# Attention output turn staged in PSUM bank 5 instead of SBUF, and an earlier first gate/up weight split on the Pool queue

A Trainium2 kernel in raw Bass, reviewed for correctness before it was run.

## The reference

~~~python
import numpy as np
import jax
import jax.numpy as jnp
def _softmax(x, axis=-1):
    return jax.nn.softmax(x, axis=axis)
def _gelu(x):
    return jax.nn.gelu(x, approximate=True)
def _silu(x):
    return jax.nn.silu(x)
def _sigmoid(x):
    return jax.nn.sigmoid(x)
def _layernorm(x, axis=-1, eps=1e-05):
    m = jnp.mean(x, axis=axis, keepdims=True)
    v = jnp.var(x, axis=axis, keepdims=True)
    return (x - m) / jnp.sqrt(v + eps)
def _scatter_add(tgt, idx, src, axis=0):
    return tgt.at[idx].add(src)
def _segment_sum(src, seg, n):
    return jax.ops.segment_sum(src, seg, n)
kernel_name = 'mk_flamingo_gated_d1_seqx_r4_cf50c5'
def setup_inputs(seed: int=0):
    np.random.seed(seed)
    _w = jnp.asarray
    def _rec_inputs():
        import jax
        import jax.numpy as jnp
        _rk = jax.random.key(seed)
        x = 7.22e-05 + 1 * jax.random.normal(jax.random.fold_in(_rk, 1), (8, 256, 512), jnp.float32)
        _lenS = 256 - jax.random.randint(jax.random.fold_in(_rk, 7), (8,), 0, max(1, 256 // 4) + 1, jnp.int32)
        _lenS2 = 256 - jax.random.randint(jax.random.fold_in(_rk, 8), (8,), 0, max(1, 256 // 4) + 1, jnp.int32)
        _ctx_2048P = jax.random.normal(jax.random.fold_in(_rk, 11), (8, 16, 512), jnp.float32)
        _ctx_2048c = jax.random.dirichlet(jax.random.fold_in(_rk, 511), 0.3 * jnp.ones((16,), jnp.float32), (8, 256))
        _ctx_2048t = jnp.einsum('bsk,bkd->bsd', _ctx_2048c, _ctx_2048P)
        _ctx_2048t = _ctx_2048t * jax.lax.rsqrt(jnp.mean(jnp.square(_ctx_2048t)) + 1e-12) * 0.953939
        ctx_2048 = 4.13588e-05 + 0.999923 * (_ctx_2048t + 0.3 * jax.random.normal(jax.random.fold_in(_rk, 611), (8, 256, 512), jnp.float32))
        _g = jax.random.normal(jax.random.fold_in(_rk, 9001), (2, 1), jnp.float32)
        _g = jnp.sign(_g) * jnp.maximum(jnp.abs(_g), 1.0) + (_g == 0) * 1.0
        g_xattn = _g[0]
        g_ffn = _g[1]
        return (x, ctx_2048, g_xattn, g_ffn)
    x, ctx_2048, g_xattn, g_ffn = _rec_inputs()
    def _L0_xattn_setup():
        import jax, jax.numpy as jnp
        import numpy as np
        import math
        EMBED = 512
        HEADS = 32
        GROUPS = 8
        GROUP_HEADS = HEADS // GROUPS
        HEAD_DIM = EMBED // HEADS
        B, S = (4, 256)
        key = jax.random.key(seed)
        ks = jax.random.split(key, 8)
        sc = 0.02
        return {'q': jax.random.normal(ks[0], (B, S, EMBED), jnp.float32), 'k': jax.random.normal(ks[1], (B, S, EMBED), jnp.float32), 'v': jax.random.normal(ks[2], (B, S, EMBED), jnp.float32), 'Wq': jax.random.normal(ks[3], (EMBED, EMBED), jnp.float32) * sc, 'Wk': jax.random.normal(ks[4], (GROUPS * HEAD_DIM, EMBED), jnp.float32) * sc, 'Wv': jax.random.normal(ks[5], (GROUPS * HEAD_DIM, EMBED), jnp.float32) * sc, 'Wfc': jax.random.normal(ks[6], (EMBED, EMBED), jnp.float32) * sc, 'bfc': jnp.zeros((EMBED,), jnp.float32)}
    _L0_xattn_all = _L0_xattn_setup()
    _L0_xattn_in = {k: v for k, v in _L0_xattn_all.items() if k in ('Wq', 'Wk', 'Wv', 'Wfc', 'bfc')}
    del _L0_xattn_all
    def _L0_ffn_setup():
        import jax, jax.numpy as jnp
        import numpy as np
        HIDDEN = 512
        INTER = 2048
        MOE_INTER = 256
        N_ROUTED = 8
        NUM_LOCAL = 8
        TOP_K = 2
        B, S = (4, 512)
        def _mlp(x, gw, uw, dw):
            g = x @ gw.T
            u = x @ uw.T
            return g * jax.nn.sigmoid(g) * u @ dw.T
        key = jax.random.key(seed)
        ks = jax.random.split(key, 8)
        std = 0.02
        return {'hidden_states': jax.random.normal(ks[0], (B, S, HIDDEN), jnp.float32), 'router_weight': jax.random.normal(ks[1], (N_ROUTED, HIDDEN), jnp.float32) * std, 'sh_gate': jax.random.normal(ks[2], (INTER, HIDDEN), jnp.float32) * std, 'sh_up': jax.random.normal(ks[3], (INTER, HIDDEN), jnp.float32) * std, 'sh_down': jax.random.normal(ks[4], (HIDDEN, INTER), jnp.float32) * std, 'r_gate': jax.random.normal(ks[5], (MOE_INTER, HIDDEN), jnp.float32) * std, 'r_up': jax.random.normal(ks[6], (MOE_INTER, HIDDEN), jnp.float32) * std, 'r_down': jax.random.normal(ks[7], (HIDDEN, MOE_INTER), jnp.float32) * std}
    _L0_ffn_all = _L0_ffn_setup()
    _L0_ffn_in = {k: v for k, v in _L0_ffn_all.items() if k in ('router_weight', 'sh_gate', 'sh_up', 'sh_down', 'r_gate', 'r_up', 'r_down')}
    del _L0_ffn_all
    return {'x': x, 'ctx_2048': ctx_2048, 'g_xattn': g_xattn, 'g_ffn': g_ffn, 'L0_xattn_Wq': _L0_xattn_in['Wq'], 'L0_xattn_Wk': _L0_xattn_in['Wk'], 'L0_xattn_Wv': _L0_xattn_in['Wv'], 'L0_xattn_Wfc': _L0_xattn_in['Wfc'], 'L0_xattn_bfc': _L0_xattn_in['bfc'], 'L0_ffn_router_weight': _L0_ffn_in['router_weight'], 'L0_ffn_sh_gate': _L0_ffn_in['sh_gate'], 'L0_ffn_sh_up': _L0_ffn_in['sh_up'], 'L0_ffn_sh_down': _L0_ffn_in['sh_down'], 'L0_ffn_r_gate': _L0_ffn_in['r_gate'], 'L0_ffn_r_up': _L0_ffn_in['r_up'], 'L0_ffn_r_down': _L0_ffn_in['r_down']}
def reference(x, ctx_2048, g_xattn, g_ffn, L0_xattn_Wq, L0_xattn_Wk, L0_xattn_Wv, L0_xattn_Wfc, L0_xattn_bfc, L0_ffn_router_weight, L0_ffn_sh_gate, L0_ffn_sh_up, L0_ffn_sh_down, L0_ffn_r_gate, L0_ffn_r_up, L0_ffn_r_down):
    import jax
    import jax.numpy as jnp
    def _L0_xattn_ref(q, k, v, Wq, Wk, Wv, Wfc, bfc):
        import jax, jax.numpy as jnp
        import numpy as np
        import math
        EMBED = 512
        HEADS = 32
        GROUPS = 8
        GROUP_HEADS = HEADS // GROUPS
        HEAD_DIM = EMBED // HEADS
        B, S = (4, 256)
        N, S_, _ = q.shape
        qh = (q @ Wq.T).reshape(N, S_, HEADS, HEAD_DIM).transpose(0, 2, 1, 3)
        kh = (k @ Wk.T).reshape(N, S_, GROUPS, HEAD_DIM).transpose(0, 2, 1, 3)
        vh = (v @ Wv.T).reshape(N, S_, GROUPS, HEAD_DIM).transpose(0, 2, 1, 3)
        kh = jnp.repeat(kh, GROUP_HEADS, axis=1)
        vh = jnp.repeat(vh, GROUP_HEADS, axis=1)
        score = jnp.einsum('bhqd,bhkd->bhqk', qh, kh) / math.sqrt(HEAD_DIM)
        attn = jax.nn.softmax(score, axis=-1)
        out = jnp.einsum('bhqk,bhkd->bhqd', attn, vh)
        out = out.transpose(0, 2, 1, 3).reshape(N, S_, EMBED)
        return out @ Wfc.T + bfc
    def _L0_ffn_ref(hidden_states, router_weight, sh_gate, sh_up, sh_down, r_gate, r_up, r_down):
        import jax, jax.numpy as jnp
        import numpy as np
        HIDDEN = 512
        INTER = 2048
        MOE_INTER = 256
        N_ROUTED = 8
        NUM_LOCAL = 8
        TOP_K = 2
        B, S = (4, 512)
        def _mlp(x, gw, uw, dw):
            g = x @ gw.T
            u = x @ uw.T
            return g * jax.nn.sigmoid(g) * u @ dw.T
        Bsz, Seq, H = hidden_states.shape
        x = hidden_states.reshape(-1, H)
        logits = x.astype(jnp.float32) @ router_weight.astype(jnp.float32).T
        topk_vals, topk_idx = jax.lax.top_k(logits, TOP_K)
        topk_w = jax.nn.softmax(topk_vals, axis=-1)
        slot_mask = (topk_idx < NUM_LOCAL).astype(topk_w.dtype)
        comb_w = jnp.sum(topk_w * slot_mask, axis=-1).astype(x.dtype)
        shared = _mlp(x, sh_gate, sh_up, sh_down)
        routed = _mlp(x, r_gate, r_up, r_down) * comb_w[:, None]
        return (shared + routed).reshape(Bsz, Seq, H)
    x = x + jnp.tanh(g_xattn[0]) * _L0_xattn_ref(_layernorm(x, axis=-1), ctx_2048, ctx_2048, L0_xattn_Wq, L0_xattn_Wk, L0_xattn_Wv, L0_xattn_Wfc, L0_xattn_bfc)
    x = x + jnp.tanh(g_ffn[0]) * _L0_ffn_ref(_layernorm(x, axis=-1), L0_ffn_router_weight, L0_ffn_sh_gate, L0_ffn_sh_up, L0_ffn_sh_down, L0_ffn_r_gate, L0_ffn_r_up, L0_ffn_r_down)
    return x
_drawn_inputs = setup_inputs
def setup_inputs(seed=0):
    import zlib
    import numpy as np
    out = dict(_drawn_inputs(seed))
    spreads = {'L0_xattn_bfc': (0.0, 0.1)}
    factors = {'L0_xattn_Wq': 8.0, 'L0_xattn_Wk': 8.0, 'L0_ffn_router_weight': 8.0}
    for name, (base, spread) in spreads.items():
        noise = np.random.default_rng([zlib.crc32(name.encode()), seed]).standard_normal(out[name].shape)
        drawn = base * np.exp(spread * noise) if base else spread * noise
        out[name] = jnp.asarray(drawn.astype(out[name].dtype))
    for name, factor in factors.items():
        out[name] = (out[name] * factor).astype(out[name].dtype)
    return out
~~~

## The kernel before

This version passed the check below.

Parts that the change does not touch are left out, as marked.

~~~python
import numpy as np
import concourse.bass as bass
from concourse import mybir
from contextlib import ExitStack
B, S, D = 8, 256, 512
HEADS, GROUPS, DH = 32, 8, 16
SHARED, ROUTED, EXPERTS = 2048, 256, 8
P = 128
T = B * S
DC = D // P
BLOCK = 2 * S
BLOCKS = T // BLOCK
TILES = BLOCK // P
HC = P // DH
CHUNKS = HEADS // HC
STEPS = 2 * CHUNKS
RH = HEADS // GROUPS
KV = GROUPS * DH
UNITS = 8
CONSTS = 1
SM = 3 * DH
MROW = SM
ST = MROW + 1
ROWS = P // 2
VW = 32
FBLOCKS = (SHARED + ROUTED) // P
PAIRS = FBLOCKS // 2
HALVES = 2
HTILES = T // P // HALVES
HTOK = T // HALVES
EPS = 1e-5
S1, S2, S3, S4, A11, A12, A22, A21 = range(8)
B22, B11, B21, T1, T2, T3, T4 = range(7)
TERMS = {1: (A11, B11), 2: (A12, B21), 3: (S4, B22), 4: (A22, T4), 5: (S1, T1), 6: (S2, T2), 7: (S3, T3)}
SLOT = 2 * P
def build(nc, x, ctxT, wq, wk, wv, wfc, bfc, g_x, g_f, w_gu, w_dn, w_r, out):
    f32, f32r = mybir.dt.float32, mybir.dt.float32r
    ALU, ACT, AX = mybir.AluOpType, mybir.ActivationFunctionType, mybir.AxisListType
    q_scr = nc.dram_tensor("q_scr", (BLOCKS, CHUNKS, P, 2, BLOCK), f32, kind="Internal").ap()
    k_scr = nc.dram_tensor("k_scr", (BLOCKS, P, 2, BLOCK), f32, kind="Internal").ap()
    kl_scr = nc.dram_tensor("kl_scr", (BLOCKS, P, BLOCK), f32, kind="Internal").ap()
    with ExitStack() as ctx:
        def sem(name):
            return ctx.enter_context(nc.semaphore(name))
        def sb(name, shape, dt=f32, where=ctx):
            return where.enter_context(nc.sbuf_tensor(name, shape, dt))
# ... lines 47 to 67 left out
        wkv_l = sb("wkv_l", [P, 2, DC, KV], f32r, att)
        xnT_h = sb("xnT_h", [P, DC, BLOCK], f32r, att)
        xnT_l = sb("xnT_l", [P, DC, BLOCK], f32r, att)
        cx_h = sb("cx_h", [P, 2, BLOCK], f32r, att)
        cx_l = sb("cx_l", [P, 2, BLOCK], f32r, att)
        cx_raw = sb("cx_raw", [P, 2, BLOCK], f32, att)
        kx_h = sb("kx_h", [P, BLOCK], f32r, att)
        kx_l = sb("kx_l", [P, BLOCK], f32r, att)
        q_st = sb("q_st", [P, CHUNKS, RH, S], f32r, att)
        k_st = sb("k_st", [P, 2, CHUNKS, S], f32r, att)
        vT = sb("vT", [P, BLOCK], f32, att)
        first_cx = ExitStack()
        cx_more = sb("cx_more", [P, 2, BLOCK], f32, first_cx)
        first_cx.close()
        aT_h0 = sb("aT_h0", [P, DC, S], f32r, att)
        aT_l0 = sb("aT_l0", [P, DC, S], f32r, att)
        wfc_h = sb("wfc_h", [P, DC, D], f32r, att)
        wfc_l = sb("wfc_l", [P, DC, D], f32r, att)
        early = ExitStack()
        wfc_raw = sb("wfc_raw", [P, DC * D], f32, early)
        early.close()
        aT_h1 = sb("aT_h1", [P, DC, S], f32r, att)
        aT_l1 = sb("aT_l1", [P, DC, S], f32r, att)
        qx_h = sb("qx_h", [P, 2, BLOCK], f32r, att)
        qx_l = sb("qx_l", [P, 2, BLOCK], f32r, att)
        probs = sb("probs", [P, 4, RH, S], f32, att)
        vals = sb("vals", [P, 2, S // P, GROUPS, VW], f32, att)
        oB = sb("oB", [P, 2 * S // VW, VW], f32, att)
        oN = sb("oN", [P, S // VW, 2 * DH], f32, att)
        aT = sb("aT", [P, 2, S], f32, att)
        tbias = sb("tbias", [P, D], f32, att)
        mcol = sb("mcol", [P, 2, 16], f32, att)
        mT = sb("mT", [16, P], f32r, att)
        rden = sb("rden", [P, 16], f32, att)
        att.close()
        def cx_at(tb, c):
            return cx_more[:, c - 2, :] if isinstance(tb, int) and tb < 2 and c >= 2 else cx_raw[:, c % 2, :]
        a_split = {True: (aT_h0, aT_h1), False: (aT_l0, aT_l1)}
        pflat = probs[:, :, :, :].rearrange("p a r s -> p (a r s)")
        wq_raw, wkv_raw = pflat[:, 0:DC * D], pflat[:, DC * D:DC * D + 2 * DC * KV]
        x7_h = sb("x7_h", [P, 7, 2, BLOCK], f32r)
        x7_l = sb("x7_l", [P, 7, 2, BLOCK], f32r)
        r1 = sb("r1", [P, BLOCK])
        raw1 = sb("raw1", [P, 8, SLOT])
        w_h1 = sb("w_h1", [P, 7, SLOT], f32r)
        w_l1 = sb("w_l1", [P, 7, SLOT], f32r)
        u2 = sb("u2", [P, BLOCK])
        u3 = sb("u3", [P, BLOCK])
        s0 = sb("s0", [P, BLOCK])
        c22 = sb("c22", [P, BLOCK])
        c12 = sb("c12", [P, BLOCK])
        hT_h = sb("hT_h", [P, 2, HTOK], f32r)
        hT_l = sb("hT_l", [P, 2, HTOK], f32r)
        dnraw = sb("dnraw", [P, 2, D])
        dn_h = sb("dn_h", [P, 2, D], f32r)
        dn_l = sb("dn_l", [P, 2, D], f32r)
        xs1 = sb("xs1", [P, TILES - 1, 8, SLOT])
        logT = sb("logT", [P, BLOCK])
        strips = sb("strips", [P, TILES, EXPERTS])
        lg = sb("lg", [P, 3, TILES, EXPERTS])
        top = sb("top", [P, HTILES, EXPERTS])
        comb = sb("comb", [P, 5, HTILES])
        raw, w_h, w_l = (raw0, raw1), (w_h0, w_h1), (w_l0, w_l1)
        twin = [ctx.enter_context(nc.psum_tensor(f"twin{i}", [P, 1024], f32)) for i in range(2)]
        bank = [twin[i // 2][:, i % 2 * 512:(i % 2 + 1) * 512] for i in range(4)]
        bank += [ctx.enter_context(nc.psum_tensor(f"bank{i}", [P, 512], f32)) for i in range(4, 8)]
        STB, OTB, PJ = bank[2:4], bank[4], bank[6:8]
        Y = bank[4:8]
        hid = bank[3], bank[2]
        in_x = [sem(f"in_x{i}") for i in range(BLOCKS)]
        in_tile = [sem(f"in_tile{j}") for j in range(TILES)]
        in_wkv, in_wq, in_wfc, in_vectors = sem("in_wkv"), sem("in_wq"), sem("in_wfc"), sem("in_vectors")
        in_cx, in_cx0 = [sem("in_cx0"), sem("in_cx1")], [sem("in_cx2"), sem("in_cx3")]
        in_gu = [sem("in_gu0"), sem("in_gu1")]
        in_dn = [sem("in_dn0"), sem("in_dn1")]
        q_wr = [sem(f"q_wr{c}") for c in range(CHUNKS)]
        k_wr, kl_wr = sem("k_wr"), sem("kl_wr")
        q_rd = [sem(f"q_rd{c}") for c in range(CHUNKS)]
        k_rd = [sem("k_rd0"), sem("k_rd1")]
        m_rd = sem("m_rd")
        stored = sem("stored")
        consts, ident_ok, wq_ok, wkv_ok, wfc_ok = sem("consts"), sem("ident_ok"), sem("wq_ok"), sem("wkv_ok"), sem("wfc_ok")
        w_hi, wq_hi, warm = sem("w_hi"), sem("wq_hi"), sem("warm")
        gate_ok, tb_ok, pool_waits = sem("gate_ok"), sem("tb_ok"), sem("pool_waits")
        ln1_stats, ln1_var, var_ok, rs_ok, nm_ok, neg_ok = (sem("ln1_stats"), sem("ln1_var"), sem("var_ok"), sem("rs_ok"),
                                                               sem("nm_ok"), sem("neg_ok"))
        cx_hi, cx_split, cx_used = sem("cx_hi"), sem("cx_split"), sem("cx_used")
        xn_ok, x_tr, x_hi, x_lo, xb_ok = sem("xn_ok"), sem("x_tr"), sem("x_hi"), sem("x_lo"), sem("xb_ok")
        q_pr, q_hi, q_lo = sem("q_pr"), sem("q_hi"), sem("q_lo")
        k_pr, k_hi, k_lo = sem("k_pr"), sem("k_hi"), sem("k_lo")
        v_cp, vt_tr, vt_cp = sem("v_cp"), sem("vt_tr"), sem("vt_cp")
        f_mm, f_add, ln2_stats, ln2_var = sem("f_mm"), sem("f_add"), sem("ln2_stats"), sem("ln2_var")
        sm_full, st_full, max_ok = [sem("sm_full0"), sem("sm_full1")], [sem("st_full0"), sem("st_full1")], sem("max_ok")
        mt_tr, mt_cp = sem("mt_tr"), sem("mt_cp")
        exp_ok, pv_ok = sem("exp_ok"), sem("pv_ok")
        ob_ok, rden_ok, norm_ok, at_ok, a_hi, a_lo = (sem("ob_ok"), sem("rden_ok"), sem("norm_ok"), sem("at_ok"),
                                                      sem("a_hi"), sem("a_lo"))
        rs2_ok, nm2_ok = sem("rs2_ok"), sem("nm2_ok")
        xn2_ok, x2_tr, x2_cp, t_ok, x7_hi, x7_ok = (sem("xn2_ok"), sem("x2_tr"), sem("x2_cp"), sem("t_ok"), sem("x7_hi"),
# ... lines 167 to 176 left out
        LOTS = (0, TILES, (BLOCKS - 1) * TILES, BLOCKS * TILES)
# ... lines 178 to 196 left out
        def blocks(eng, body):
            body(0, True, False)
            with eng.Fori(1, BLOCKS - 1) as t:
                body(t, False, False)
            body(BLOCKS - 1, False, True)
        def pairs(eng, body):
            for half in range(HALVES):
# ... lines 204 to 208 left out
        LAST_BANK = (4, 5, 6, 7, 1, 0, 4, 5)
        LAST_ADDED = ((0, 1, 5, 4, 6, 7, 2, 3), tuple(range(HTILES)))
# ... lines 211 to 213 left out
        def _(sp):
# ... lines 215 to 283 left out
            read_k(0, 0)
            read_q(0, 0, 0, 0, True)
            read_q(0, 0, 1, 0, True)
            load_cx(1, 2)
            load_cx(1, 3)
            read_q(0, 0, 2, 0, True)
            sp.dma_start(wfc_raw[:, :], wfc).then_inc(in_wfc, 16)
            put_max(0, 0)
# ... lines 292 to 332 left out
            def pair(half, m):
                M = PAIRS * half + m
# ... lines 335 to 356 left out
        def _(pool):
# ... lines 358 to 370 left out
            g.memset(power[:, :], -0.5)
            g.memset(vals[:, :, :, :, DH:VW], 1.0).then_inc(order, 1)
            pool.wait_ge(order, 2)
            def deviations(lot):
# ... lines 375 to 426 left out
            N = STEPS * BLOCKS
# ... lines 428 to 467 left out
            def block_sums(G, f, after):
# ... lines 469 to 478 left out
                g.tensor_tensor(w[:, S2, :], w[:, S1, :], w[:, A11, :], ALU.subtract).then_inc(sums, 1)
                pool.wait_ge(sums, 4 * G + 3)
                g.tensor_tensor(w[:, S4, :], w[:, A12, :], w[:, S2, :], ALU.subtract).then_inc(sums, 1)
            def split_gu(G, f):
                if is_at(G, 1):
                    pool.wait_ge(st_full[0], UNITS // 2 * N)
                    pool.wait_ge(st_full[1], UNITS // 2 * N)
                if not (isinstance(G, int) and G < 2):
                    pool.wait_ge(full[3], G - 1)
                pool.wait_ge(sums, 4 * G + 4)
                pool.sem_inc(pool_waits)
                g.tensor_copy(w_h[f][:, :, :], raw[f][:, 0:7, :]).then_inc(gu_hi, 1)
                pool.wait_ge(gu_hi, G + 1)
                for part in (slice(0, 2), slice(2, 4), slice(4, 6), slice(6, 7)):
                    last = g.tensor_tensor(w_l[f][:, part, :], raw[f][:, part, :], w_h[f][:, part, :].bitcast(f32),
                                           ALU.subtract)
                last.then_inc(gu_ok, 1)
            def split_dn(G, f, M):
                pool.wait_ge(in_dn[f], 16 * M + 16)
                if not is_at(M, 0):
                    pool.wait_ge(y_full, HTILES * M)
                pool.sem_inc(pool_waits)
                g.tensor_copy(dn_h[:, f, :], dnraw[:, f, :]).then_inc(dn_hi, 1)
                pool.wait_ge(dn_hi, G + 1)
                g.tensor_tensor(dn_l[:, f, :], dnraw[:, f, :], dn_h[:, f, :].bitcast(f32), ALU.subtract).then_inc(dn_ok, 1)
            roots2(0, 0, HTILES)
            block_sums(0, 0, False)
            for j in range(TILES):
                differences(j)
                split_x(j)
            split_gu(0, 0)
            block_sums(1, 1, False)
            def pair(half, m):
                M = PAIRS * half + m
                at_end = half == HALVES - 1 and is_at(m, PAIRS - 1)
                after_turn = half == 1 and is_at(m, 0)
                split_gu(2 * M + 1, 1)
                if after_turn:
                    pool.wait_ge(x7_ok, TILES + 1 + 2 * 7)
                if not at_end:
                    block_sums(2 * M + 2, 0, True)
                if after_turn:
                    split_gu(2 * M + 2, 0)
                for f in range(2):
                    split_dn(2 * M + f, f, M)
                if not at_end:
                    if not after_turn:
                        split_gu(2 * M + 2, 0)
                    block_sums(2 * M + 3, 1, True)
                if half == 0 and is_at(m, 0):
                    roots2(1, HTILES, 2 * HTILES)
                    means2(HTILES, 2 * HTILES)
            pairs(pool, pair)
        @block.scalar
        def _(act):
            def copy(out, in_):
                return nc.scalar.activation(out, in_, ACT.Copy)
            def normalise(lot, i, to):
# ... lines 537 to 545 left out
            def cx_high(tb, c):
# ... lines 547 to 550 left out
                if not (isinstance(tb, int) and tb == 0 and c < 2):
                    act.wait_ge(cx_used, DC * tb + c - 1)
                copy(cx_h[:, c % 2, :], cx_at(tb, c)).then_inc(cx_hi, 1)
            def x_high(tb, j):
                act.wait_ge(x_tr, TILES * tb + j + 1)
                if not (isinstance(tb, int) and tb == 0):
                    act.wait_ge(q_pr, CHUNKS * tb)
                copy(xnT_h[:, :, j * P:(j + 1) * P],
                     x_bank(tb, j)[:, :].rearrange("p (c q) -> p c q", c=DC)).then_inc(x_hi, 1)
            def q_high(tb, oc):
# ... lines 561 to 564 left out
                else:
                    act.wait_ge(q_wr[(oc + 2) % 4], 32 * (tb + 1) if oc >= 2 else 32 * tb)
                copy(qx_h[:, oc % 2, :], q_bank(tb, oc)[:, :]).then_inc(q_hi, 1)
            def k_high(tb):
                act.wait_ge(k_pr, tb + 1)
                if not (isinstance(tb, int) and tb == 0):
                    act.wait_ge(k_wr, 32 * tb)
                    act.wait_ge(kl_wr, 16 * tb)
                copy(kx_h[:, :], PJ[0][:, :]).then_inc(k_hi, 1)
            def v_copy(tb):
                act.wait_ge(cx_used, DC * (tb + 1))
                if not (isinstance(tb, int) and tb == 0):
                    act.wait_ge(vt_tr, 2 * tb)
                copy(vT[:, :], PJ[1][:, :]).then_inc(v_cp, 1)
            def vt_copy(tb, bb):
                act.wait_ge(vt_tr, 2 * tb + bb + 1)
                if not (isinstance(tb, int) and tb == 0):
                    act.wait_ge(pv_ok, 4 * (STEPS * (tb - 1) + CHUNKS * (bb + 1)))
                copy(vals[:, bb, :, :, 0:DH],
                     PJ[(bb + 1) % 2][:, 0:S].rearrange("p (k g d) -> p k g d", k=S // P, g=GROUPS)).then_inc(vt_cp, 1)
            def m_copy(n):
                act.wait_ge(mt_tr, n + 1)
                if not (isinstance(n, int) and n == 0):
                    act.wait_ge(m_rd, 32 * n)
                nc.scalar.activation(mT[:, :], OTB[0:16, 0:P], ACT.Copy, scale=-1.0).then_inc(mt_cp, 1)
            def wfc_high(half):
                act.wait_ge(in_wfc, 16)
                w = slice(half * DC * D // 2, (half + 1) * DC * D // 2)
                copy(wfc_h[:, :, :].rearrange("p c n -> p (c n)")[:, w], wfc_raw[:, w]).then_inc(w_hi, 1)
            act.wait_ge(in_wkv, 32)
            copy(wkv_h[:, :, :, :].rearrange("p a c n -> p (a c n)"), wkv_raw).then_inc(w_hi, 1)
            cx_high(0, 0)
            xn_tile(0, 0)
# ... lines 598 to 623 left out
            nc.scalar.activation(tgx[:, :], gates[:, 0:1], ACT.Tanh).then_inc(gate_ok, 1)
            nc.scalar.activation(tgf[:, :], gates[:, 1:2], ACT.Tanh).then_inc(gate_ok, 1)
            for c in range(2):
                q_high(0, c)
                first_q(c)
                cx_high(1, c)
            q_high(0, 2)
            first_q(2)
            vt_copy(0, 0)
            vt_copy(0, 1)
            q_high(0, 3)
            first_q(3)
            act.wait_ge(wq_ok, 2)
            act.wait_ge(wkv_ok, 1)
            cx_high(1, 2)
            cx_high(1, 3)
            m_copy(0)
            wfc_high(0)
            wfc_high(1)
            k_high(1)
            v_copy(1)
            def a_high(n, c, bb, batch):
                act.wait_ge(at_ok, n + 1)
                if isinstance(n, int) and n == 0:
                    act.wait_ge(cx_split, 2 * DC)
                if not (isinstance(batch, int) and batch < 2):
                    act.wait_ge(f_mm, 2 * (batch - 1))
                copy(a_split[True][bb][:, c, :], aT[:, c % 2, :]).then_inc(a_hi, 1)
            def x2_tile(half, k):
                if k == 0:
                    act.wait_ge(nm2_ok, half + 1)
                    act.wait_ge(x_tr, T // P)
                if half:
                    act.wait_ge(x2_tr, HTILES + k - 3)
                elif k >= 2:
                    act.wait_ge(x2_tr, k - 1)
                if half and k == 0:
                    act.wait_ge(x7_ok, TILES)
                normalise(1, tile_at(half, k), xn_slot(half, k)).then_inc(xn2_ok, 1)
            def x2_copy(half, k, source):
                act.wait_ge(x2_tr, HTILES * half + k + 1)
                if half == 0 and k >= 4:
                    act.wait_ge(x7_ok, k // 2 - 1)
                to = slot_of(half, k // 2) if half else staged(k // 2)
                lot = to[:, 0:2, :] if k % 2 else to[:, 1 + B11:2 + B21, :]
                copy(lot.rearrange("p a k -> p (a k)"), source[:, :]).then_inc(x2_cp, 1)
            def body(t, first, last):
                nx = t + 1
                for s in range(STEPS):
                    n = STEPS * t + s
                    for u in range(UNITS):
                        kt, half, e = u // 4, u // 2 % 2, u % 2
                        p = 2 * kt + e
                        act.wait_ge(st_full[e], UNITS // 2 * n + u // 2 + 1)
                        if half == 0 and not (first and s == 0):
# ... lines 679 to 728 left out
            def high(G, M, f, run):
                act.wait_ge(hid_ok[run], G + 1)
                if f == 0 and run == 0:
                    if is_at(M, 0):
                        act.wait_ge(f_mm, T // P)
                    else:
                        act.wait_ge(y_full, HTILES * M)
                copy(hT_h[:, f, run * BLOCK:(run + 1) * BLOCK], hid[run][:, :]).then_inc(h_hi[run], 1)
            def quad(G, M, f, prior, turn):
                act.wait_ge(full[1], G + 1)
                if not is_at(G, 0):
                    act.wait_ge(u3_ok, G)
                copy(r1[:, :], bank[0][:, :]).then_inc(r1_ok, 1)
                if is_at(G, 0):
                    a_high(STEPS * BLOCKS - 1, CHUNKS - 1, 1, B - 1)
# ... lines 744 to 762 left out
            def x7_first_high():
                act.wait_ge(t_ok, 8 * TILES)
                act.wait_ge(full[3], FBLOCKS)
                hi = x7_h[:, :, :, :].rearrange("p a c q -> p (a c) q")[:, :, 0:P]
                copy(hi, xs0[:, 1:8, :].rearrange("p a (c q) -> p (a c) q", c=2)).then_inc(x7_hi, 1)
            def x7_rest_high(b, c):
                copy(x7_h[:, b, c, P:].rearrange("p (j q) -> p j q", q=P),
                     xs1[:, :, 1 + b, c * P:(c + 1) * P]).then_inc(x7_hi, 1)
            def pair(half, m):
                M = PAIRS * half + m
                turn = half == 0 and is_at(m, PAIRS - 1)
                quad(2 * M, M, 0, not is_at(m, 0), turn)
                quad(2 * M + 1, M, 1, True, turn)
                if is_at(m, 0):
                    act.wait_ge(comb_ok, 5 * half + 1)
# ... lines 778 to 787 left out
        def _(dve):
            v = nc.vector
            def low(out, psum, high):
                return v.tensor_tensor(out, psum, high.bitcast(f32), ALU.subtract)
            def aggregate(lot, i, done):
                v.bn_aggr(mv[:, lot, i, :], stats[:, i, :]).then_inc(done, 1)
            def x_low(tb, j):
                dve.wait_ge(x_hi, TILES * tb + j + 1)
                sl = slice(j * P, (j + 1) * P)
                low(xnT_l[:, :, sl], x_bank(tb, j)[:, :].rearrange("p (c q) -> p c q", c=DC),
                    xnT_h[:, :, sl]).then_inc(x_lo, 1)
            def q_low(tb, oc):
                dve.wait_ge(q_hi, CHUNKS * tb + oc + 1)
                low(qx_l[:, oc % 2, :], q_bank(tb, oc)[:, :], qx_h[:, oc % 2, :]).then_inc(q_lo, 1)
            def k_low(tb):
                dve.wait_ge(k_hi, tb + 1)
                low(kx_l[:, :], PJ[0][:, :], kx_h[:, :]).then_inc(k_lo, 1)
            def maxima(n, w, par):
                qt, half = w // 2, w % 2
# ... lines 807 to 842 left out
            def cx_low(c):
                dve.wait_ge(cx_hi, c + 1)
                if c >= 2:
                    dve.wait_ge(cx_used, c - 1)
                low(cx_l[:, c % 2, :], cx_at(0, c), cx_h[:, c % 2, :]).then_inc(cx_split, 1)
            def wq_low(half):
                dve.wait_ge(wq_hi, half + 1)
                w = slice(half * DC * D // 2, (half + 1) * DC * D // 2)
                low(wq_l[:, :, :].rearrange("p c n -> p (c n)")[:, w], wq_raw[:, w],
                    wq_h[:, :, :].rearrange("p c n -> p (c n)")[:, w]).then_inc(wq_ok, 1)
            v.memset(k_st[:, :, :, :].bitcast(f32), 1.0).then_inc(consts, 1)
# ... lines 854 to 876 left out
            for i in range(TILES, TILES + 2):
                tile_stats(i)
            v.memset(wr[:, :, :], 0.0).then_inc(wr_ok, 1)
            dve.wait_ge(in_vectors, 64)
            dve.wait_ge(wr_ok, 1)
            v.tensor_copy(wr[:, :, 0:EXPERTS], wr_raw[:, :].rearrange("p (c e) -> p c e", c=DC)).then_inc(wr_ok, 1)
            q_low(0, 0)
            dve.wait_ge(gate_ok, 2)
            v.tensor_scalar(tbias[:, :], tbias[:, :], tgx[:, :], None, ALU.mult).then_inc(tb_ok, 1)
            for i in range(TILES + 2, 2 * TILES):
                tile_stats(i)
            q_low(0, 1)
            dve.wait_ge(in_x[2], 16)
            for i in range(2 * TILES, 3 * TILES):
                if i == 2 * TILES + 2:
                    q_low(0, 2)
                tile_stats(i)
            aggregates(1)
            aggregates(2)
            for w in range(UNITS // 2):
                maxima(0, w, 0)
                if w == 0:
                    q_low(0, 3)
            for w in range(UNITS // 2):
                maxima(1, w, 1)
            def a_low(n, c, bb):
                dve.wait_ge(a_hi, n + 1)
                low(a_split[False][bb][:, c, :], aT[:, c % 2, :], a_split[True][bb][:, c, :]).then_inc(a_lo, 1)
            def norm2_rows(lot, a, b):
                dve.wait_ge(rs2_ok, lot + 1)
                v.scalar_tensor_tensor(nmr[:, 1, a:b], mv[:, 1, a:b, 0], -1.0, rstd[:, 1, a:b],
                                       ALU.mult, ALU.mult).then_inc(nm2_ok, 1)
            def o_turn(n):
                dve.wait_ge(pv_ok, 4 * n + 4)
                v.transpose(oB[:, :, :].rearrange("p b w -> p (b w)"), OTB[:, :]).then_inc(ob_ok, 1)
            def inverse(n):
                dve.wait_ge(ob_ok, n + 1)
                v.reciprocal(rden[:, :], oB[:, :, DH]).then_inc(rden_ok, 1)
            def divide(n, c):
                dve.wait_ge(rden_ok, n + 1)
                inv = rden[:, :].rearrange("p (g b) -> p g b", g=2).unsqueeze(3).to_broadcast([P, 2, S // VW, DH])
                v.tensor_tensor(oN[:, :, :].rearrange("p b (g d) -> p g b d", g=2),
                                oB[:, :, 0:DH].rearrange("p (g b) d -> p g b d", g=2), inv, ALU.mult).then_inc(norm_ok, 1)
                dve.wait_ge(norm_ok, n + 1)
                if not (isinstance(n, int) and n < 2):
                    dve.wait_ge(a_lo, n - 1)
                v.transpose(aT[:, c % 2, :], oN[:, :, :].rearrange("p b w -> p (b w)")).then_inc(at_ok, 1)
            def body(t, first, last):
                nx = t + 1
                for s in range(STEPS):
                    n = STEPS * t + s
                    prev = not (first and s == 0)
                    for u in range(UNITS):
                        if u % 2 == 0 and (not last or s + 2 < STEPS):
                            maxima(n + 2, u // 2, s % 2)
                        if first and (s, u) == (0, 0):
                            k_low(nx)
                        if not last and (s, u) in ((1, 0), (2, 0)):
                            x_low(nx, 2 * s - 1)
                        if first and s in (0, 2, 3, 4) and u == 6:
                            dve.wait_ge(in_x[BLOCKS - 1], 16)
                            tile_stats(T // P - TILES + max(s - 1, 0))
                        if first and s == 5 and u == 0:
                            aggregates(BLOCKS - 1)
                        if prev:
                            if u == 1:
                                o_turn(n - 1)
                            if u == 2:
                                inverse(n - 1)
                            if u == 3:
                                divide(n - 1, (s - 1) % CHUNKS)
                            if u == 7:
                                if first and s == 5:
                                    dve.wait_ge(wfc_ok, 2)
# ... lines 951 to 985 left out
            N = STEPS * BLOCKS
# ... lines 987 to 1045 left out
            def quad(half, m, f):
                M = PAIRS * half + m
                G = 2 * M + f
# ... lines 1049 to 1066 left out
                if after_turn:
                    accumulate(0, M - 1, 6, bank[LAST_BANK[6]], True)
                if f == 0 and not is_at(m, 0):
                    for j in range(HTILES):
                        accumulate(half, M - 1, j, Y[j % 4], False)
                        if j == 3 and is_at(m, PAIRS - 1):
                            weights(half)
# ... lines 1074 to 1085 left out
                if after_turn:
                    for j in (7, 2, 3):
                        accumulate(0, M - 1, j, bank[LAST_BANK[j]], True)
                dve.wait_ge(full[4], G + 1)
                add(bank[3][:, :], bank[3], u3).then_inc(c21_ok, 1)
# ... lines 1091 to 1116 left out
            def pair(half, m):
                M = PAIRS * half + m
# ... lines 1119 to 1124 left out
                if is_at(m, PAIRS - 1):
                    h_low(2 * M + 1, 1, 1)
                    if half == 0:
                        for j in (0, 1):
                            accumulate(half, M, j, bank[LAST_BANK[j]], True)
                        x7_first_low()
                        for i in range(len(X7_ORDER)):
                            if i < 2:
                                accumulate(half, M, 5 - i, bank[LAST_BANK[5 - i]], True)
                            for c in range(2):
                                x7_rest_low(i, c)
                            if X7_ORDER[i] == T1:
                                second_sum(2 * M + 2)
                    else:
                        for j in range(HTILES):
                            accumulate(half, M, j, bank[LAST_BANK[j]], True)
            pairs(dve, pair)
        @block.tensor
        def _(pe):
            mm = nc.tensor.matmul
            N = STEPS * BLOCKS
            def three(out, a_h, a_l, b_h, b_l, start, stop, onto=False):
                mm(out, a_h, b_l, start=start, stop=False, skip_group_check=onto)
                mm(out, a_l, b_h, start=False, stop=False, skip_group_check=onto)
                return mm(out, a_h, b_h, start=False, stop=stop, skip_group_check=onto)
            def tr(out, in_):
                return nc.tensor.transpose(out, in_, ident[:, :])
# ... lines 1152 to 1177 left out
            def f_part(t, bb, qt, c):
                if qt == 0:
                    pe.wait_ge(a_lo, STEPS * t + CHUNKS * bb + c + 1)
                w = slice(qt * P, (qt + 1) * P)
                a_h, a_l = a_split[True][bb], a_split[False][bb]
                last = three(f_bank(t, bb, qt)[:, :], a_h[:, c, w], a_l[:, c, w], wfc_h[:, c, :], wfc_l[:, c, :],
                             c == 0, c == DC - 1)
                if c == DC - 1:
                    last.then_inc(f_mm, 1)
            def sm_pair(n, s, v, bb, c):
# ... lines 1188 to 1193 left out
                for j in range(2):
                    for e in range(2):
                        rows = slice(e * ROWS, e * ROWS + SM)
                        last = mm(sm_twin(n, v)[:, e * 2 * S + j * S:e * 2 * S + (j + 1) * S],
                                  q_st[rows, c, 2 * half + j, qt * P:(qt + 1) * P], k_st[rows, bb, c, :],
                                  start=True, stop=True)
                        if j == 1:
                            last.then_inc(sm_full[e], 1)
            def st_pair(n, v, bb, c):
# ... lines 1203 to 1207 left out
                for e in range(2):
                    rows = slice(e * ROWS, e * ROWS + ST)
                    mm(STB[e][:, :], k_st[rows, bb, c, kt * P:(kt + 1) * P], q_st[rows, c, 2 * half:2 * half + 2, :],
                       start=True, stop=True).then_inc(st_full[e], 1)
            def pv_unit(n, p, bb, c):
                kt, g2 = p // 2, p % 2
                pe.wait_ge(exp_ok, UNITS * n + 4 * kt + 4)
                if p == 0 and not (isinstance(n, int) and n == 0):
                    pe.wait_ge(ob_ok, n)
                for r in range(RH):
                    last = mm(OTB[32 * r:32 * r + VW, g2 * S:(g2 + 1) * S], vals[:, bb, kt, 2 * c + g2, :],
                              probs[:, p, r, :], start=p == 0, stop=kt == 1, skip_group_check=True)
                last.then_inc(pv_ok, 1)
            def mt_job(n, par):
                pe.wait_ge(max_ok, UNITS * n + UNITS)
                if not (isinstance(n, int) and n < 2):
                    pe.wait_ge(ob_ok, n - 1)
                tr(OTB[0:16, 0:P], mcol[:, par, :]).then_inc(mt_tr, 1)
            def x2_job(half, k, to):
                pe.wait_ge(xn2_ok, HTILES * half + k + 1)
# ... lines 1228 to 1230 left out
            def keep_warm(count):
                for _ in range(count):
                    last = mm(bank[5][:, :], k_st[:, 0, 0, 0:P], k_st[:, 0, 0:2, :], start=True, stop=True)
                return last
            def bridge(count):
                for _ in range(count):
                    mm(bank[5][:, :], wq_h[:, 0, 0:P], wq_h[:, 0, :], start=True, stop=True)
            pe.wait_ge(consts, CONSTS)
            keep_warm(24)
# ... lines 1240 to 1482 left out
            for p in (2, 3):
                pv_unit(N - 1, p, 1, CHUNKS - 1)
            def product(k, f, to, onto, turned=False):
                a, b = TERMS[k]
                if turned:
# ... lines 1488 to 1498 left out
            def down_bank(M, j):
                if is_at(M, 0) and j < 4:
                    pe.wait_ge(f_add, T // P)
                    pe.wait_ge(ob_ok, N)
                elif is_at(M, PAIRS) and j < 4:
                    pe.wait_ge(acc_ok, HTILES * PAIRS)
# ... lines 1505 to 1543 left out
            def logits(half):
                pe.wait_ge(wr_ok, 2)
                if half == 1:
# ... lines 1547 to 1549 left out
                    for c in range(2):
                        w = slice(c * P, (c + 1) * P)
                        for strip, (at, chunk) in enumerate(strips_of):
                            mm(bank[4][32 * strip:32 * strip + 32, 0:P], wr[:, chunk + c, :], xs0[:, at, w],
                               start=c == 0, stop=c == 1, skip_group_check=True)
                        for strip, (at, chunk) in enumerate(strips_of):
                            last = mm(bank[4][32 * strip:32 * strip + 32, P:BLOCK], wr[:, chunk + c, :], xs1[:, :, at, w],
                                      start=False, stop=c == 1, skip_group_check=True)
                    last.then_inc(lg_mm, 1)
                    return
                pe.wait_ge(ob_ok, N)
                for c in range(2):
                    for part in (x7_l, x7_h):
# ... lines 1563 to 1575 left out
            def quad(half, m, f):
                M = PAIRS * half + m
                G = 2 * M + f
# ... lines 1579 to 1585 left out
                if turned:
                    pe.wait_ge(acc_ok, HTILES * M - 5)
                product(1, f, bank[0], False, turned)
                if not opening:
                    pe.wait_ge(u3_ok, G)
                if turned:
                    pe.wait_ge(acc_ok, HTILES * M - 4)
                product(6, f, bank[1], False, turned)
                pe.wait_ge(r1_ok, G + 1)
                product(2, f, bank[0], True, turned)
                pe.wait_ge(u2_ok, G + 1)
                product(7, f, bank[1], True, turned)
                if opening:
                    for qt in range(2):
# ... lines 1600 to 1614 left out
                else:
                    pe.wait_ge(h_lo[1], G)
                product(5, f, bank[2], False, turned)
                if half == 0 and is_at(m, PAIRS - 1) and f == 0:
                    pe.wait_ge(acc_ok, HTILES * M)
                    for k in range(4):
                        x2_job(1, k, Y[k])
                if not opening:
                    pe.wait_ge(h_lo[0], G)
                product(4, f, bank[3], False, turned)
                pe.wait_ge(c22_ok, G + 1)
                product(3, f, bank[2], True, turned)
# ... lines 1627 to 1641 left out
_OUT = (B, S, D)
def kernel(**inputs):
# ... lines 1644 to 1670 left out
    args = {k: nc.dram_tensor(k, v.shape, mybir.dt.from_np(v.dtype), kind="ExternalInput").ap()
            for k, v in arrays.items()}
    out = nc.dram_tensor("out", (T, D), mybir.dt.float32, kind="ExternalOutput").ap()
# ... lines 1674 to 1677 left out
~~~

## The change

The 32x32-turned attention output `oB` and the normalised, re-turned tile `aT` move out of SBUF into PSUM bank 5. `aT` shares the first 256 columns of that bank and loses its second buffer. `divide` and `a_low` then have only one SBUF tensor input each, and ScalarE reads `aT` from its nearer memory. On Pool, `split_gu(0, 0)` runs before the four `differences`/`split_x` tiles, so the first feed-forward weights are ready sooner.

~~~diff
--- before.py
+++ after.py
@@ -91,11 +91,9 @@
         qx_h = sb("qx_h", [P, 2, BLOCK], f32r, att)
         qx_l = sb("qx_l", [P, 2, BLOCK], f32r, att)
         probs = sb("probs", [P, 4, RH, S], f32, att)
         vals = sb("vals", [P, 2, S // P, GROUPS, VW], f32, att)
-        oB = sb("oB", [P, 2 * S // VW, VW], f32, att)
         oN = sb("oN", [P, S // VW, 2 * DH], f32, att)
-        aT = sb("aT", [P, 2, S], f32, att)
         tbias = sb("tbias", [P, D], f32, att)
         mcol = sb("mcol", [P, 2, 16], f32, att)
         mT = sb("mT", [16, P], f32r, att)
         rden = sb("rden", [P, 16], f32, att)
@@ -131,8 +129,10 @@
         twin = [ctx.enter_context(nc.psum_tensor(f"twin{i}", [P, 1024], f32)) for i in range(2)]
         bank = [twin[i // 2][:, i % 2 * 512:(i % 2 + 1) * 512] for i in range(4)]
         bank += [ctx.enter_context(nc.psum_tensor(f"bank{i}", [P, 512], f32)) for i in range(4, 8)]
         STB, OTB, PJ = bank[2:4], bank[4], bank[6:8]
+        oB = bank[5][:, :].rearrange("p (b w) -> p b w", w=VW)
+        aT = bank[5][:, 0:S]
         Y = bank[4:8]
         hid = bank[3], bank[2]
         in_x = [sem(f"in_x{i}") for i in range(BLOCKS)]
         in_tile = [sem(f"in_tile{j}") for j in range(TILES)]
@@ -502,12 +502,12 @@
                 pool.wait_ge(dn_hi, G + 1)
                 g.tensor_tensor(dn_l[:, f, :], dnraw[:, f, :], dn_h[:, f, :].bitcast(f32), ALU.subtract).then_inc(dn_ok, 1)
             roots2(0, 0, HTILES)
             block_sums(0, 0, False)
+            split_gu(0, 0)
             for j in range(TILES):
                 differences(j)
                 split_x(j)
-            split_gu(0, 0)
             block_sums(1, 1, False)
             def pair(half, m):
                 M = PAIRS * half + m
                 at_end = half == HALVES - 1 and is_at(m, PAIRS - 1)
@@ -647,9 +647,9 @@
                 if isinstance(n, int) and n == 0:
                     act.wait_ge(cx_split, 2 * DC)
                 if not (isinstance(batch, int) and batch < 2):
                     act.wait_ge(f_mm, 2 * (batch - 1))
-                copy(a_split[True][bb][:, c, :], aT[:, c % 2, :]).then_inc(a_hi, 1)
+                copy(a_split[True][bb][:, c, :], aT).then_inc(a_hi, 1)
             def x2_tile(half, k):
                 if k == 0:
                     act.wait_ge(nm2_ok, half + 1)
                     act.wait_ge(x_tr, T // P)
@@ -900,16 +900,16 @@
             for w in range(UNITS // 2):
                 maxima(1, w, 1)
             def a_low(n, c, bb):
                 dve.wait_ge(a_hi, n + 1)
-                low(a_split[False][bb][:, c, :], aT[:, c % 2, :], a_split[True][bb][:, c, :]).then_inc(a_lo, 1)
+                low(a_split[False][bb][:, c, :], aT, a_split[True][bb][:, c, :]).then_inc(a_lo, 1)
             def norm2_rows(lot, a, b):
                 dve.wait_ge(rs2_ok, lot + 1)
                 v.scalar_tensor_tensor(nmr[:, 1, a:b], mv[:, 1, a:b, 0], -1.0, rstd[:, 1, a:b],
                                        ALU.mult, ALU.mult).then_inc(nm2_ok, 1)
             def o_turn(n):
                 dve.wait_ge(pv_ok, 4 * n + 4)
-                v.transpose(oB[:, :, :].rearrange("p b w -> p (b w)"), OTB[:, :]).then_inc(ob_ok, 1)
+                v.transpose(bank[5][:, :], OTB[:, :]).then_inc(ob_ok, 1)
             def inverse(n):
                 dve.wait_ge(ob_ok, n + 1)
                 v.reciprocal(rden[:, :], oB[:, :, DH]).then_inc(rden_ok, 1)
             def divide(n, c):
@@ -919,9 +919,9 @@
                                 oB[:, :, 0:DH].rearrange("p (g b) d -> p g b d", g=2), inv, ALU.mult).then_inc(norm_ok, 1)
                 dve.wait_ge(norm_ok, n + 1)
                 if not (isinstance(n, int) and n < 2):
                     dve.wait_ge(a_lo, n - 1)
-                v.transpose(aT[:, c % 2, :], oN[:, :, :].rearrange("p b w -> p (b w)")).then_inc(at_ok, 1)
+                v.transpose(aT, oN[:, :, :].rearrange("p b w -> p (b w)")).then_inc(at_ok, 1)
             def body(t, first, last):
                 nx = t + 1
                 for s in range(STEPS):
                     n = STEPS * t + s
~~~

## The check

The check is the build for the chip, then a run in the instruction-level simulator with its race detector on. The run must end, and the outputs must be finite and agree with the reference within bounds. The ways it can end:

A. it passes
B. a data race: two accesses to the same memory (SBUF, PSUM or DRAM) that nothing orders, a PSUM bank conflict among them
C. a semaphore race: a wait that different increments can meet, or an increment or clear that is not ordered with a wait and can change what the wait sees
D. deadlock or hang: instructions wait on each other for ever, whether the build finds the cycle, the simulator stops, or the run times out
E. NaN or inf turns up in an output or on the way
F. wrong values: finite, but they differ from the reference by more than the check allows
G. a read of memory that was never written or still holds another tile's data, or an access out of bounds
H. the build refuses the kernel: no space, an operand or instruction that the hardware rules do not allow, or a check of the builder such as low-precision accumulation
I. the chip stops the program with an error

## The review, before the run

**Bank 5 inside one step.** `o_turn(n)` fills all 512 columns. `inverse` waits `ob_ok >= n+1`, and `divide` waits `rden_ok`. The turn that overwrites columns 0:256 comes only after `dve.wait_ge(norm_ok, n + 1)`, so `oB` has been consumed by then. `a_high` waits `at_ok >= n+1` and `a_low` waits `a_hi >= n+1`. No other visible VectorE access to bank 5 lies between the turn and `a_low`, so ScalarE and VectorE do not meet in the bank.

**Bank 5 across steps: the least trusted place.** The wait before `aT` is written is still `a_lo, n - 1`, the count for two buffers. One buffer would need `n`. In addition, `o_turn(n)` now overwrites `aT` of n-1 and waits only for `pv_ok >= 4n+4`.
- At n=5, `a_low(4)` appears to run at u=7 of step 5; the `wfc_ok` wait placed there fits that. `o_turn(5)` runs at u=1 of step 6.
- The ScalarE read `a_high(4)` is ordered, because `a_low(4)` waited `a_hi >= 5` earlier on the same queue.
- The VectorE read in `a_low(4)` precedes the write in `o_turn(5)` only by program order, with a `maxima` usually between them. This is write-after-read on a strict FIFO engine. Values are safe, but a detector that wants a semaphore here too would report it.
- The read-after-write pairs keep their semaphores.

**Other users of bank 5.**
- `keep_warm` and `bridge` write it. Those visible are at start-up, and `pv_ok` from later PE work orders them before `o_turn(0)`.
- The named loop banks skip 5: `STB, OTB, PJ = bank[2:4], bank[4], bank[6:8]`.
- `f_bank`, `x_bank`, `q_bank` and the half-0 `x2_job` targets are not shown. Any of them using bank 5 inside the loop, with no wait that orders it against these accesses, would be a race.
- In the feed-forward part, `down_bank` waits `f_add >= T // P`. That implies the last `f_part`, hence `a_lo >= N`, so the final `aT` has been read.

**PSUM rules.**
- Each VectorE instruction has one PSUM tensor input: `divide` reads `oB` with SBUF `rden`, and `a_low` reads `aT` with SBUF `a_h`. That meets the one-PSUM-input limit on the Trainium skill's PSUM page.
- All writes are fp32, and Pool touches neither buffer.
- `o_turn` is now a PSUM-to-PSUM 32x32 turn. The PSUM source was already in use; the PSUM destination is new and carries a small build risk.

**SBUF overlay.** The attention buffers after `vals` slide down.
- By the visible sizes, and assuming `wq_h`, `wq_l` and `wkv_h` stand in the omitted lines, `logT` used to lie on `oB` and `strips`..`comb` on `oN`. Now `logT` covers `oN` and half of `tbias`, and the small buffers cover most of the rest of `tbias`.
- `logits(0)` needs `ob_ok >= N` and the finished x7 operands. Pool produces those after its bias work, if that is where `tbias` is read.
- `oN`'s last read is behind `at_ok`, then `a_hi`, which `a_low(N-1)` waits on. This looks safe, though the `logT` writer is not shown.

**Pool reorder.** `split_gu(0, 0)` needs `sums >= 4`, which `block_sums(0, 0, False)` just before it supplies. G=0 skips the `st_full` and `full[3]` waits, and no new wait is added, so no cycle arises. `gu_hi` and `gu_ok` still count by G. `w_h0` and `w_l0` appear to lie outside the attention overlay; only G=1 carries an overlay wait.

**Counts, shapes, numerics.** No increment was added or removed. `oB[:, :, DH]` is still [P, 16] and `aT` is [P, 256]. `OTB` is fully written on 128 partitions. The arithmetic is unchanged.

The same-queue write-after-read and the hidden bank helpers stay open. FIFO order and the gap in the bank names make a pass slightly more likely.

Chances: A 0.49, B 0.37, C 0.01, D 0.02, E 0.01, F 0.03, G 0.02, H 0.04, I 0.01.
Forecast: A.

## The result

The version failed with a data race.

~~~text
RaceCondition: Single-core race (core 0)
WRITE(bank5) without proper synchronization with prior op READ(bank5) which is DVE instruction #72, but this WRITE is only synchronized with DVE instructions through #71.
Prior Instruction I-2805 : DVE TensorTensor wait:S[a_hi]>=1 out=[dt.float32r@aT_l0_set:[[1024, 128], [1, 256]]] in=[dt.float32@bank5_set:[[512, 128], [1, 256]], dt.float32@aT_h0_set:[[1024, 128], [1, 256]]] op=AluOpType.subtract  update:S[a_lo]++1
Current Instruction I-2813 : DVE StreamTranspose wait:S[pv_ok]>=8 out=[dt.float32@bank5_set:[[512, 128], [1, 512]]] in=[dt.float32@bank4_set:[[512, 128], [1, 512]]]  update:S[ob_ok]++1
~~~

## Why

**The pair.** The tool names two VectorE instructions.
- The prior one is a TensorTensor subtract with `wait:S[a_hi]>=1`. `a_low(n, c, bb)` waits `a_hi, n + 1`, so this is `a_low(0)`. It reads `aT`, which is now `bank[5][:, 0:S]`; the tool shows 256 columns of bank 5.
- The current one is a StreamTranspose with `wait:S[pv_ok]>=8`. `o_turn(n)` waits `pv_ok, 4 * n + 4`, and 8 gives n = 1. It writes all 512 columns of bank 5 and so overwrites the `aT` of step 0.

**Why nothing orders them.** `a_low(0)` announces the end of its read through `a_lo`. `o_turn(1)` waits only on `pv_ok`. By the message, the write is synchronized only with VectorE instructions through #71. `a_low(0)` is #72, one past that. The two instructions are on one queue, in the right order, and the detector does not accept queue order as completion of the earlier read.

**Why the old version passed here.** `oB` and `aT` were separate SBUF tensors, so `o_turn` never touched `aT`. `aT` had two halves, chosen by `c % 2`. The turn in `divide(n)` overwrote the half last read by `a_low(n-2)`, and it waited `a_lo, n - 1`, which says that `a_low(0)` to `a_low(n-2)` are done. The change made two new reuses of an earlier step's `aT`:
- `o_turn(n)` overwrites the `aT` of n-1, with no `a_lo` wait at all.
- `divide(n)` overwrites the single `aT` while still waiting for the two-buffer count, `a_lo, n - 1`.

The first is the one reported, because `o_turn(n)` comes before `divide(n)` for every n.

**Smallest repair (not run).** Add to `o_turn`, before the transpose:

`if not (isinstance(n, int) and n == 0): dve.wait_ge(a_lo, n)`

- `a_low` adds one to `a_lo` per step, so a count of n means `a_low(n-1)` has finished. For n = 1 this waits for exactly the instruction in the message.
- `a_low(0)` stands before `o_turn(1)` on the VectorE queue, as the message shows. If the left-out lines keep that order for every n, each wait is met by earlier work on the same queue and cannot form a cycle.
- The wait also covers `divide(n)`. Its turn follows `o_turn(n)` through `ob_ok`, `rden_ok` and `norm_ok`. The old `a_lo, n - 1` wait then adds nothing.
- Changing only the `divide` wait to `a_lo, n` would not help, since `o_turn(n)` has already written by then.

This gives the write a real completion to wait for, so it cures the missing order and does not merely quiet the detector. Giving `aT` its own memory again, with two halves, would remove both reuses.

**Lines with no part in it.** The move of `split_gu(0, 0)` on Pool does not appear in the message. The ScalarE read of `aT` in `a_high(0)` is ordered, because `a_low(0)` waited on `a_hi`.

**Not settled.** The run stopped at its first race. Whether `f_bank`, `x_bank` or other hidden helpers also meet bank 5, and whether the rest of the new layout is clean, is not shown. Which instruction is #71, and which chain of waits covers it, is not shown either.

## On a chip

Harm looks unlikely but is not ruled out: the reader comes first on VectorE's strict FIFO queue, and outside the last two steps of the last block the visible loop puts the first `maxima` of a step between the likely place of `a_low`, at the end of the step before, and `o_turn`, though the `a_low` call itself is in left-out lines. The Trainium skill's "VectorE: DVE Perf Modes" page measures stale same-engine reads after writes without a semaphore, cured by a semaphore or one intervening VectorE op. It gives no measurement for a write after a read, so the harmless outcome is an inference.

## The review in hindsight

The review found the cause and chose another letter. It wrote that the VectorE read in `a_low(4)` "precedes the write in `o_turn(5)` only by program order" and that a detector wanting a semaphore "would report it". It then closed with "FIFO order and the gap in the bank names make a pass slightly more likely". The question it left open, and leaned the wrong way on, was whether queue order on one engine satisfies the detector for a write after a read.

The code above gives a sign of the answer. In the passing version, `divide` already holds `dve.wait_ge(a_lo, n - 1)`, a VectorE wait on a VectorE increment, before a VectorE write over a buffer that `a_low` read. The ScalarE read does not explain it, because `a_low` itself waited on `a_hi` earlier on the same queue. That leaves the same-engine write after read as its evident purpose.

The review also noted that one buffer "would need `n`" and that `o_turn(n)` has no `a_lo` wait at all. Those two remarks with that wait point to B. It worked its example at n = 5, although the same gap opens at n = 1, where the tool stopped.

The checks on `a_high` ordering and the Pool reorder are consistent with the message.

## What to carry to other kernels

When two buffers are merged, or a double buffer becomes single, list every writer of the shared bytes and find the wait that proves the last reader finished; the old count fits the old number of buffers. An earlier writer in the chain, here the full-bank turn, may need the wait that only a later writer had. Here the race detector reported a write after a read on VectorE's queue, where its message shows no synchronization between the two instructions beyond their order. A wait by an engine on its own semaphore in a passing version is a sign that such order is needed.
